# A change to a kernel

A Trainium2 kernel in Tile. Each change is traced through the code before it is run; then its result is given, and at the end why.

## The kernel

This version passes the check below. Parts that the changes do not touch are left out, as marked.

~~~python
from contextlib import ExitStack
import numpy as np
import concourse.bass as bass
import concourse.tile as tile
from concourse import mybir
from concourse._compat import with_exitstack
from concourse.masks import make_identity
F32 = mybir.dt.float32
BF16 = mybir.dt.bfloat16
I32 = mybir.dt.int32
AF = mybir.ActivationFunctionType
ALU = mybir.AluOpType
AX = mybir.AxisListType
P = 128
B = 16
GB = 4
NG = B // GB
GT = GB * P
D = 128
CH = 512
EPS = 1e-5
NH = 16
DK = 8
NSLOT = 64
LOWEST = -3.0e38
BIG = 2.0**100
PIECE = 1
LAG = 2
COLS = ["hb", "cb", "qb", "kb", "bq2", "bk2", "bq3", "bk3", "ihr", "ihz", "ihn", "hhr", "hhz", "hhn"]
ROWS = [
# ... lines 31 to 33 left out
NROWS = sum(n for _, n in ROWS)
CONSTS = [("hm", 4), ("up", 128), ("lt4", 16), ("lt8", 64), ("lt16", 256)]
NCONSTS = sum(n for _, n in CONSTS)
def offsets(pack):
    at, n = {}, 0
    for name, width in pack:
        at[name] = (n, width)
        n += width
    return at
@with_exitstack
def flamingo(ctx, tc, x_in, ctx_in, mask_in, w1, w2, w3, wslot, wsmall, slots, cols_in, rows_in, consts_in,
             gu0, dn0, gu1, dn1, gu3, dn3, out):
# ... lines 46 to 63 stand in the diff
        a = ap.unsqueeze(axis)
        shape = list(a.shape)
        shape[axis] = n
        return a.to_broadcast(shape)
    def mm(o, l, r, start=True, stop=True):
        nc.tensor.matmul(out=o, lhsT=l, rhs=r, start=start, stop=stop)
    def load(name, src, dtype=F32):
        t = const.tile(list(src.shape), dtype, tag=name, name=name)
# ... lines 72 to 92 stand in the diff
        return t
    def weights_by_head(name, src):
        t = blank(name, [P, 4, P])
        for n in range(2):
            for s in range(2):
                o = t[:, 2 * n + s, :].rearrange("p (i x) -> p i x", i=4)
                a = src[:, n * D + 64 * s:n * D + 64 * s + 64].rearrange("p (j i d) -> p j i d", j=2, i=4)
# ... lines 100 to 116 stand in the diff
    SL = load("slots", slots)
    W3, W3H = load("w3", w3[:, 2 * D:3 * D]), weights_by_head("w3h", w3)
# ... lines 119 to 125 stand in the diff
        return rows[:, at:at + n]
    def col(name):
        i = COLS.index(name)
        return cols[:, i:i + 1]
    def con(name):
        at, n = CON[name]
        return consts[:, at:at + n]
    ident = const.tile([P, P], F32, tag="ident", name="ident")
# ... lines 134 to 144 left out
    tgf = const.tile([P, 4], F32, tag="tgf", name="tgf")
    nc.scalar.activation(tgf[:], row("gf"), AF.Tanh)
    def gated_row(name, gate):
        t = const.tile([P, D], F32, tag="g" + name, name="g" + name)
        nc.vector.tensor_scalar(t[:], row(name), gate, None, ALU.mult)
        return t
    ob1 = gated_row("ob", tgx[:, 1:2])
# ... lines 152 to 191 stand in the diff
        n = o.shape[2]
        p = mm_tile()
        mm(p[:, :n], w, src)
        for j in range(2):
            nc.vector.tensor_scalar(o[:, j, :], p[:, :n], con("hm")[:, j:j + 1], hcol[f"{name}{s}{j}"], ALU.mult, ALU.add)
    def transpose_probs(p, np_, nk):
        pt = split(tr_tile())
        for j in range(4):
            nc.tensor.transpose(pt[:nk, j, :np_], p[:np_, j, :nk], ident[:np_, :np_])
        o = work.tile([P, 4, P], F32, tag="pts", name="pts", bufs=3)
        nc.any.tensor_copy(o[:nk, :, :np_], pt[:nk, :, :np_])
        return o
    def softmax_exp(s, n, scale):
        k = s.shape[2]
        mx = small.tile([P, 4], F32, tag="mx", name="mx")
        nc.vector.tensor_reduce(mx[:, :n], s, AX.X, ALU.max)
        e = work.tile([P, CH], F32, tag="se", name="se")
        e3 = e[:, :n * k].rearrange("p (n k) -> p n k", n=n)
        nc.vector.tensor_tensor(e3, s, bc(mx[:, :n], 2, k), ALU.subtract)
# ... lines 211 to 217 stand in the diff
        vj, vi = bc(v[:], 2, n), bc(v[:], 3, n)
        nc.vector.tensor_tensor(g4, vj, vi, ALU.is_gt)
        nc.vector.tensor_tensor(e4, vj, vi, ALU.is_equal)
        e3 = eq.rearrange("p (t k) -> p t k", t=GB)
        nc.gpsimd.tensor_tensor(e3, e3, bc(lt, 1, GB), ALU.mult)
# ... lines 223 to 238 stand in the diff
        p = split(mm_tile()[:, :GB * n])
        for t in range(GB):
# ... lines 241 to 267 stand in the diff
        pairs = small.tile([P, GB * ngrp, 6], F32, tag="pairs", name="pairs")
        nc.vector.tensor_tensor(pairs[:, :, 0:3], s3[:, :, 0:3], s3[:, :, 1:4], ALU.add)
        nc.vector.tensor_tensor(pairs[:, :, 3:5], s3[:, :, 0:2], s3[:, :, 2:4], ALU.add)
        nc.vector.tensor_tensor(pairs[:, :, 5:6], s3[:, :, 0:1], s3[:, :, 3:4], ALU.add)
        gs = small.tile([P, GB, ngrp], F32, tag="gs", name="gs")
        nc.vector.tensor_reduce(gs[:].rearrange("p t g -> p (t g)"), pairs[:], AX.X, ALU.max)
        gm = earlier_or_greater(gs, ngrp, lt, top_grp, "g" + tag)
        gf = small.tile([P, GB, ngrp], F32, tag="gf", name="gf")
        nc.vector.tensor_scalar(gf[:], gm[:], fill, fill, ALU.mult, ALU.subtract)
        m = small.tile([P, GB, n], F32, tag="m", name="m")
        m3 = m[:].rearrange("p t (g k) -> p (t g) k", g=ngrp)
        flat = lambda a: a[:].rearrange("p t g -> p (t g)")
        nc.vector.tensor_tensor(m3, s3, bc(flat(gm), 2, n // ngrp), ALU.mult)
        nc.vector.tensor_tensor(m3, m3, bc(flat(gf), 2, n // ngrp), ALU.add)
        if topk == 8:
            sel, _ = top8(m, n, tag)
        else:
# ... lines 285 to 296 stand in the diff
        if width >= P:
            sides = [(slice(0, P), rows_d[:])]
        else:
            two = rows_d[:].rearrange("(e s) t -> s e t", s=P // width)
            sides = [(slice(i * width, (i + 1) * width), two[i]) for i in range(P // width)]
# ... lines 302 to 373 stand in the diff
    own = blank("own", [P, 4, 32])
    for r in range(4):
        nc.gpsimd.memset(own[:, r, DK * r:DK * r + DK], 1.0)
    perm = work.tile([P, 2, P], F32, tag="pts", name="perm", bufs=3)
    nc.gpsimd.memset(perm[:], 0.0)
    for s in range(2):
# ... lines 380 to 383 left out
    at = COLS.index("bq2")
    pp = tr_tile()
# ... lines 386 to 398 left out
    def values(n, h0, nh, src, bias):
        o = vp[:, 0:n, 24:].rearrange("p t (h x) -> p t h x", h=NH)[:, :, h0:h0 + nh, 0:DK]
        shape = dict(t=n, h=nh)
        nc.vector.tensor_tensor(o, src.rearrange("p (t h d) -> p t h d", **shape),
                                bias.rearrange("p (t h d) -> p t h d", **shape), ALU.add)
    def value(rows, t, h):
        at = 24 + 32 * h - DK * (h % 4)
# ... lines 406 to 424 stand in the diff
        cT = const.tile([P, GT], F32, tag=f"cT{g}", name=f"cT{g}")
        nc.any.tensor_copy(cT[:], pt[:])
        CT.append(cT)
        xn = normed(g)
        ps = split(mm_tile())
        for t in range(GB):
            b = cT[:, t * P:(t + 1) * P]
            mm(ps[:, t, :], b, b)
        sm = work.tile([P, GB, P], F32, tag="pts", name="sm", bufs=3)
        nc.vector.tensor_tensor(sm[:], ps, bc(tri[:], 1, GB), ALU.mult)
        po = split(acc_tile())
        for t in range(GB):
            mm(po[:, t, :], sm[:, t, :], xn[:, t, :])
# ... lines 438 to 445 stand in the diff
        nc.vector.tensor_copy(l[:], p)
# ... lines 447 to 462 stand in the diff
        v = act.tile([P, GB, D], F32, tag="a3", name="v1")
        nc.vector.tensor_tensor(v[:], pv, bc(row("vb"), 1, GB), ALU.add)
        ps = split(mm_tile())
        for t in range(GB):
            b = slice(t * P, (t + 1) * P)
            mm(ps[:, t, :], qT[:, b], kT[:, b])
        e = softmax_exp(ps, GB, float(np.float32(1.0) / np.sqrt(np.float32(D))))
        pn = over_sum(e, P, "sm2", work)
        pts = transpose_probs(pn, P, P)
        po = acc_tile()
        for t in range(GB):
            mm(po[:, t * P:(t + 1) * P], v[:, t, :], pts[:, t, :])
        aT = act.tile([P, GT], F32, tag="oT", name="aT")
        nc.vector.tensor_tensor(aT[:], po[:], qT[:], ALU.add)
        py = split(mm_tile())
# ... lines 478 to 488 stand in the diff
    nc.vector.tensor_reduce(some[:], maskf[:], AX.X, ALU.max)
    anyr = const.tile([P, P], F32, tag="mscale", name="anyr")
    nc.vector.tensor_scalar(anyr[:], ones[:], some[:], None, ALU.mult)
    nc.vector.tensor_scalar(maskf[:], maskf[:], some[:], None, ALU.subtract)
    pp = tr_tile()
    mm(pp[:, 0:P], anyr[:], ident[:])
    someb = const.tile([P, P], F32, tag="mbias", name="someb")
    nc.vector.tensor_copy(someb[:], pp[:, 0:P])
    pp = tr_tile()
    nc.tensor.transpose(pp[:, 0:P], maskf[:], ident[:])
    mbT = const.tile([P, P], BF16, tag="mbT", name="mbT")
    nc.vector.tensor_scalar(mbT[:], pp[:, 0:P], BIG, None, ALU.mult)
    mb = const.tile([P, P], BF16, tag="mb", name="mb")
    nc.vector.tensor_scalar(mb[:], maskf[:], BIG, None, ALU.mult)
    identb = const.tile([P, P], BF16, tag="identb", name="identb")
    nc.vector.tensor_copy(identb[:], ident[:])
    bvr = const.tile([P, GB, D], F32, tag="bvr", name="bvr")
# ... lines 506 to 516 stand in the diff
            nc.vector.scalar_tensor_tensor(split(qT[:, s, :]), split(p), hcol[f"bq2{s}"], bc(someb[:], 1, GB),
                                           ALU.add, ALU.mult)
            keys_by_head(kTm[:, s], W2H[:, 2 + s, :], CT[g][:], "bk2", s)
        pv = mm_tile()
        for t in range(GB):
            mm(pv[:, t * P:(t + 1) * P], CT[g][:, t * P:(t + 1) * P], w(W2, 0))
        values(GB, 0, NH, pv[:], bvr)
        oT = act.tile([P, GT], F32, tag="oT", name="oT2")
        for t in range(GB):
# ... lines 526 to 537 left out
            pt = tr_tile()
# ... lines 539 to 542 left out
            for i in range(4):
                nc.tensor.matmul(out=split(ps[i]), lhsT=identb[:], rhs=bc(mbT[:], 1, 4), start=True, stop=False,
                                 skip_group_check=True)
            for s in range(2):
                for j in range(2):
                    for i in range(4):
# ... lines 549 to 559 stand in the diff
        for t in range(GB):
            mm(py[:, t, :], oT[:, t * P:(t + 1) * P], w(W2, 1))
        add_gated(g, py, tgx[:, 2:3])
    S = const.tile([NSLOT, D], F32, tag="S", name="S")
    nc.vector.tensor_scalar(S[:], SL[:, 0:D], SL[:, D:D + 1], None, ALU.mult)
    w2T, b1 = SL[:, D + 1:D + 1 + NSLOT], SL[:, D + 1 + NSLOT:D + 2 + NSLOT]
# ... lines 566 to 568 left out
    pp = mm_tile()
# ... lines 570 to 572 left out
    pp = mm_tile()
# ... lines 574 to 576 left out
    pp = tr_tile()
    nc.tensor.transpose(pp[:, :NSLOT], S[:], ident[:NSLOT, :NSLOT])
    hsT = const.tile([P, NSLOT], F32, tag="hsT", name="hsT")
    nc.vector.tensor_copy(hsT[:], pp[:, :NSLOT])
    pp = mm_tile()
    for i in range(3):
        mm(pp[:, i * NSLOT:(i + 1) * NSLOT], w(WS, 3 + i), hsT[:])
# ... lines 584 to 597 stand in the diff
        mm(ph[:NSLOT, :], w1a, xnT[:])
        hT = act.tile([NSLOT, GT], F32, tag="a0", name="hTs")
        nc.scalar.activation(hT[:], ph[:NSLOT, :], AF.Gelu, bias=c1[:])
# ... lines 601 to 611 stand in the diff
            mm(pi4[:, 0, t, :], xn[:, t, :], alpha[:, t, :])
            mm(pi4[:, 1, t, :], ones[:], alpha[:, t, :])
        wg = work.tile([P, 2, N4], F32, tag="se", name="wg")
        ws, giT = wg[:, 0, :], wg[:, 1, :]
        nc.vector.tensor_scalar(ws, pi[:, N4:], 1e-8, None, ALU.add)
        nc.vector.reciprocal(ws, ws)
        nc.vector.tensor_tensor(giT, pi[:, :N4], ws, ALU.mult)
        prz, pn = mm_tile(), mm_tile()
# ... lines 620 to 646 stand in the diff
            b = slice(t * P, (t + 1) * P)
            mm(po[:, b], sv[:, t, :], alT[:, b])
        oT = act.tile([P, GT], F32, tag="oT", name="oT")
        nc.any.tensor_copy(oT[:], po[:])
        py = split(mm_tile())
        for t in range(GB):
            mm(py[:, t, :], oT[:, t * P:(t + 1) * P], w(WS, 7))
        add_gated(g, py, tgf[:, 2:3])
    HALF = P // 2
    bv3r = const.tile([P, GB + 2, 64], F32, tag="bv3r", name="bv3r")
# ... lines 657 to 670 stand in the diff
        nc.scalar.activation(qa, p[:], AF.Identity, bias=hcol["bq30"])
        p = mm_tile()
        mm(p[:, :G2], W3H[:, 1, :], xnT[:, 0:GT:2])
        nc.scalar.activation(qb, p[:, :G2], AF.Identity, bias=hcol["bq31"])
        keys_by_head(ka, W3H[:, 2, :], CT[g][:], "bk3", 0)
        keys_by_head(kb, W3H[:, 3, :], even, "bk3", 1)
# ... lines 677 to 683 left out
        oa = act.tile([P, 2, P], F32, tag="oT", name="oa3")
        ob = act.tile([P, 2, HALF], F32, tag="a0", name="ob3")
        for p in range(2):
# ... lines 687 to 695 left out
            pt = tr_tile()
# ... lines 697 to 699 left out
            nc.vector.tensor_tensor(qa[:, pb], pt[:, 0:2 * P], qa[:, pb], ALU.add)
            ps = [mm_tile() for _ in range(4)]
            for u in range(2):
                b = slice((2 * p + u) * P, (2 * p + u + 1) * P)
                for j in range(2):
                    for i in range(4):
# ... lines 706 to 716 stand in the diff
        for p in range(2):
            for u in range(2):
                b = slice((2 * p + u) * HALF, (2 * p + u + 1) * HALF)
                for i in range(4):
                    rr = slice(32 * i, 32 * i + 32)
                    nc.tensor.matmul(out=ps[i][u * HALF:(u + 1) * HALF, p], lhsT=qb[rr, b], rhs=kb[rr, :, b],
# ... lines 723 to 725 left out
        pt = tr_tile()
# ... lines 727 to 729 left out
        ps = [mm_tile()[:, 0:G2].rearrange("p (a k) -> p a k", a=4) for _ in range(4)]
        for p in range(2):
            for j in range(2):
                for u in range(2):
                    b = slice((2 * p + u) * HALF, (2 * p + u + 1) * HALF)
                    for i in range(4):
# ... lines 736 to 748 stand in the diff
        pz = [mm_tile() for _ in range(2)]
        for p in range(2):
            at = slice(p * HALF, (p + 1) * HALF)
            mm(pz[p][:, 0:P], ob[at].rearrange("p u q -> p (u q)"), WO3[at, 1, :])
        z = act.tile([P, 2, D], F32, tag="a1", name="z3")
# ... lines 754 to 780 stand in the diff
    def gate_up(gate, up, more=None):
        parts = []
        for c in range(0, gate.shape[1], CH):
            parts += [gate[:, c:c + CH], up[:, c:c + CH]]
        return cat(parts + list(more or ()))
    def down(*parts):
        a = np.concatenate(parts, axis=0)
        return np.ascontiguousarray(a.reshape(-1, P, D).transpose(1, 0, 2))
# ... lines 789 to 801 left out
    cols = [x1("hb"), x1("cb"), x1("qb"), x1("kb"), x2("bq"), x2("bk"), x3("b_q"), x3("b_k")]
    cols += list(s("gru_bih").reshape(3, D)) + list(s("gru_bhh").reshape(3, D))
    a["cols"] = np.ascontiguousarray(np.stack(cols, axis=1))
    rows = [f("g_xattn"), f("g_ffn"), s("tau"), f("L1_ffn_bias"), f("L3_ffn_gate_bias"), s("b2")]
# ... lines 806 to 808 left out
    up = np.zeros((P, P), np.float32)
    for q in range(P):
        at = max((q + 0.5) * 0.5 - 0.5, 0.0)
# ... lines 812 to 814 left out
    lt = [np.tile(np.tri(n, k=-1, dtype=np.float32).reshape(1, -1), (P, 1)) for n in (4, 8, 16)]
# ... lines 816 to 824 left out
def kernel(**inputs):
# ... lines 826 to 829 left out
    for name, a in _arrays(inputs).items():
        arrays[f"in_{name}"] = np.ascontiguousarray(a)
        args.append(nc.dram_tensor(f"in_{name}", a.shape, mybir.dt.from_np(a.dtype), kind="ExternalInput").ap())
# ... lines 833 to 840 left out
~~~

## The check

Each version is built for the chip and then run in the instruction-level simulator with its race detector on. The run must end, and the outputs must be finite and agree with the reference within bounds. A version can fail by a data race, a semaphore race, a deadlock, NaN or inf, wrong values, a read of memory that it has not written, or a refusal by the build. The simulator fills memory that was never written with NaN and refuses most reads of bytes that still belong to an earlier tile. Tile gives a tile its slot at its first write; tiles of one tag take their slots in the order in which the code first writes them, while other ready work may be reordered; a deadlock over slots is found when the kernel is built. The race detector takes semaphore waits and drains, with what follows from them, as order. Queue order serves between TensorE's matmuls and transposes, except in the row-tile case below; on another engine it does not order a compute instruction's write after an earlier compute instruction's read, whatever the distance. It also counts as data races, when nothing orders them, two engines on one PSUM bank and 32-partition quadrant, reads included; two matmuls from different row tiles of one tiling mode into one bank and quadrant; and two Pool instructions in which different Q7 cores both read or both write the same 16 partitions, the cores being counted from each operand's start partition. A wait on an engine's compute instruction covers its earlier compute instructions. Most reads of SBUF or PSUM bytes last written under another tensor's name are refused, padding included.

## Change 1, to the kernel above

~~~diff
--- before.py
+++ after.py
@@ -46,18 +46,23 @@
     nc = tc.nc
     PSUM = bass.MemoryType.PSUM
     const = ctx.enter_context(tc.tile_pool(name="const", bufs=1))
-    wffn = ctx.enter_context(tc.tile_pool(name="wffn", bufs=1))
+    wffn = ctx.enter_context(tc.tile_pool(name="wffn", bufs=4))
     act = ctx.enter_context(tc.tile_pool(name="act", bufs=2))
     work = ctx.enter_context(tc.tile_pool(name="work", bufs=2))
     small = ctx.enter_context(tc.tile_pool(name="small", bufs=2))
-    ps_mm = ctx.enter_context(tc.tile_pool(name="ps_mm", bufs=6, space=PSUM))
-    ps_acc = ctx.enter_context(tc.tile_pool(name="ps_acc", bufs=2, space=PSUM))
+    ps_mm = ctx.enter_context(tc.tile_pool(name="ps_mm", bufs=4, space=PSUM))
+    ps_one = ctx.enter_context(tc.tile_pool(name="ps_one", bufs=1, space=PSUM))
+    side = ["m"]
+    def tag_of(name):
+        return name + side[0]
+    def one_bank(tag):
+        return ps_one.tile([P, CH], F32, tag=tag, name=tag)
     def mm_tile():
-        return ps_mm.tile([P, CH], F32, tag="mm", name="mm")
+        return one_bank("pu") if side[0] == "x" else ps_mm.tile([P, CH], F32, tag="mm", name="mm")
     def tr_tile():
-        return ps_mm.tile([P, CH], F32, tag="mm", name="tr")
+        return one_bank("pg") if side[0] == "x" else ps_mm.tile([P, CH], F32, tag="mm", name="tr")
     def acc_tile():
-        return ps_acc.tile([P, CH], F32, tag="acc", name="acc")
+        return one_bank("acc" if side[0] == "x" else "po")
     def split(ap, n=GB):
         return ap.rearrange("p (t d) -> p t d", t=n)
     def bc(ap, axis, n):
@@ -72,21 +77,21 @@
         nc.sync.dma_start(t[:], src)
         return t
     X, C = [], []
-    for g in range(NG):
+    def load_group(g):
         xg = const.tile([P, GB, D], F32, tag=f"x{g}", name=f"x{g}")
         nc.sync.dma_start(xg[:], x_in[g * GB:(g + 1) * GB].rearrange("b s d -> s b d"))
         X.append(xg)
         cg = act.tile([P, GB, D], F32, tag="oT", name="cg")
         nc.sync.dma_start(cg[:], ctx_in[g * GB:(g + 1) * GB].rearrange("b s d -> s b d"))
         C.append(cg)
-        if g == 0:
-            rows = const.tile([P, NROWS], F32, tag="rows", name="rows")
-            nc.sync.dma_start(rows[:], rows_in.to_broadcast([P, NROWS]))
-            consts = load("consts", consts_in)
-            wsm = load("wsmall", wsmall)
-            cols = load("cols", cols_in)
-            at = dict(offsets(CONSTS))["up"][0]
-            nc.sync.dma_start(consts[P // 2:, at:at + P], consts_in[:P // 2, at:at + P])
+    load_group(0)
+    rows = const.tile([P, NROWS], F32, tag="rows", name="rows")
+    nc.sync.dma_start(rows[:], rows_in.to_broadcast([P, NROWS]))
+    consts = load("consts", consts_in)
+    wsm = load("wsmall", wsmall)
+    cols = load("cols", cols_in)
+    at = dict(offsets(CONSTS))["up"][0]
+    nc.sync.dma_start(consts[P // 2:, at:at + P], consts_in[:P // 2, at:at + P])
     def blank(name, shape):
         t = const.tile(shape, F32, tag=name, name=name)
         nc.gpsimd.memset(t[:], 0.0)
@@ -100,17 +105,27 @@
                 for j in range(2):
                     nc.sync.dma_start(o[:, :, DK * j:DK * j + DK], a[:, j])
         return t
-    def load_ffn(name, gu, dn):
-        tg = wffn.tile(list(gu.shape), F32, tag="gu", name="gu" + name)
-        td = wffn.tile(list(dn.shape), F32, tag="dn", name="dn" + name)
-        half = gu.shape[1] // 2
-        nc.sync.dma_start(tg[:, :half], gu[:, :half])
-        nc.sync.dma_start(tg[:, half:], gu[:, half:])
-        nc.sync.dma_start(td[:], dn)
-        return tg, td
-    GU0, DN0 = load_ffn("0", gu0, dn0)
+    def load_ffn(name, gu, dn, nk, shared):
+        parts, where = [], []
+        routed = nk - shared
+        if shared:
+            t = wffn.tile([P, shared, 3, P], F32, tag="ws", name="ws" + name, bufs=1)
+            for a in range(2):
+                nc.sync.dma_start(t[:, :, a], gu[:, (2 * routed + a * shared) * P:(2 * routed + (a + 1) * shared) * P]
+                                  .rearrange("p (k f) -> p k f", f=P))
+            nc.sync.dma_start(t[:, :, 2], dn[:, routed:])
+            where += [(t[:, k], routed + k) for k in range(shared)]
+        for k0 in range(0, routed, 4):
+            t = wffn.tile([P, 3, CH], F32, tag="wq", name="wq" + name)
+            nc.sync.dma_start(t[:, 0:2], gu[:, 2 * k0 * P:2 * (k0 + 4) * P].rearrange("p (a f) -> p a f", a=2))
+            nc.sync.dma_start(t[:, 2], dn[:, k0:k0 + 4].rearrange("p k d -> p (k d)"))
+            where += [(t[:, :, k * P:(k + 1) * P], k0 + k) for k in range(4)]
+        return where
+    load_group(1)
+    FW = {0: load_ffn("0", gu0, dn0, 16, 0)}
     W1 = load("w1", w1)
-    GU1, DN1 = load_ffn("1", gu1, dn1)
+    for g in range(2, NG):
+        load_group(g)
     mask_i = load("mask", mask_in, I32)
     W2, W2H = load("w2", w2[:, 2 * D:]), weights_by_head("w2h", w2)
     WS = load("wslot", wslot)
@@ -119,7 +134,6 @@
     WO3 = const.tile([P, 2, D], F32, tag="wo3", name="wo3")
     for u in range(2):
         nc.sync.dma_start(WO3[u * P // 2:(u + 1) * P // 2], w3[:, 3 * D:].rearrange("(s p) d -> p s d", s=2))
-    GU3, DN3 = load_ffn("3", gu3, dn3)
     ROW, CON = offsets(ROWS), offsets(CONSTS)
     def row(name):
         at, n = ROW[name]
@@ -152,40 +166,40 @@
     ob2 = gated_row("bo2", tgx[:, 2:3])
     obs = gated_row("bos", tgf[:, 2:3])
     ob3 = gated_row("bo3", tgx[:, 3:4])
-    def transposed(src, tag, pool):
+    def transposed(src, tag, pool, bufs):
         pt = tr_tile()
         for t in range(GB):
             nc.tensor.transpose(pt[:, t * P:(t + 1) * P], src[:, t, :], ident[:])
-        o = pool.tile([P, GT], F32, tag=tag, name=tag)
+        o = pool.tile([P, GT], F32, tag=tag, name=tag, bufs=bufs)
         nc.any.tensor_copy(o[:], pt[:])
         return o
     def normed(g):
         x = X[g]
-        st = small.tile([P, GB, 6], F32, tag="st", name="st")
-        mv = small.tile([P, GB, 2], F32, tag="mv", name="mv")
+        st = small.tile([P, GB, 6], F32, tag=tag_of("st"), name="st")
+        mv = small.tile([P, GB, 2], F32, tag=tag_of("mv"), name="mv")
         for t in range(GB):
             nc.vector.bn_stats(st[:, t, :], x[:, t, :])
         for t in range(GB):
             nc.vector.bn_aggr(mv[:, t, :], st[:, t, :])
-        ve = small.tile([P, GB], F32, tag="ve", name="ve")
+        ve = small.tile([P, GB], F32, tag=tag_of("ve"), name="ve")
         nc.vector.tensor_scalar(ve[:], mv[:, :, 1], EPS, None, ALU.add)
-        rs = small.tile([P, GB], F32, tag="rs", name="rs")
+        rs = small.tile([P, GB], F32, tag=tag_of("rs"), name="rs")
         nc.gpsimd.tensor_tensor(rs[:], ve[:], neghalf[:], ALU.pow)
-        xn = act.tile([P, GB, D], F32, tag="xn", name="xn")
+        xn = act.tile([P, GB, D], F32, tag=tag_of("xn"), name="xn", bufs=1 if side[0] == "x" else 2)
         for t in range(GB):
             nc.vector.tensor_scalar(xn[:, t, :], x[:, t, :], mv[:, t, 0:1], rs[:, t:t + 1], ALU.subtract, ALU.mult)
         return xn
     def normed_T(g):
         xn = normed(g)
-        return xn, transposed(xn, "xnT", xnT_pool)
+        return xn, transposed(xn, tag_of("xnT"), act, 2 if side[0] == "x" else 1)
     def add_gated(g, y, gate):
         nc.vector.scalar_tensor_tensor(X[g][:], y, gate, X[g][:], ALU.mult, ALU.add)
     def add_row(g, r):
         nc.gpsimd.tensor_tensor(X[g][:], X[g][:], bc(r[:], 1, GB), ALU.add)
-    def linear_T(w, src, tag, bias):
+    def linear_T(w, src, tag, bias, bufs=None):
         p = mm_tile()
         mm(p[:], w, src[:])
-        o = act.tile([P, GT], F32, tag=tag, name=tag)
+        o = act.tile([P, GT], F32, tag=tag, name=tag, bufs=bufs)
         nc.scalar.activation(o[:], p[:], AF.Identity, bias=bias)
         return o
     def keys_by_head(o, w, src, name, s):
@@ -211,7 +225,7 @@
         nc.scalar.activation(e3, e3, AF.Exp, scale=scale)
         return e3
     def earlier_or_greater(v, n, lt, k, tag):
-        both = act.tile([P, 2, GB * n * n], F32, tag="kTm", name="rank_in")
+        both = act.tile([P, 2, GB * n * n], F32, tag="rank_in", name="rank_in", bufs=1)
         gt, eq = both[:, 0, :], both[:, 1, :]
         g4 = gt.rearrange("p (t i j) -> p t i j", t=GB, i=n)
         e4 = eq.rearrange("p (t i j) -> p t i j", t=GB, i=n)
@@ -223,16 +237,16 @@
         nc.gpsimd.tensor_tensor(gt, gt, eq, ALU.add)
         rank = small.tile([P, GB, n], F32, tag="rank", name="rank")
         nc.vector.tensor_reduce(rank[:], g4, AX.X, ALU.add)
-        sel = small.tile([P, GB, n], F32, tag="sel", name="sel")
+        sel = small.tile([P, GB, n], F32, tag=tag_of("sel"), name="sel", bufs=2 if side[0] == "x" else 1)
         nc.vector.tensor_scalar(sel[:], rank[:], float(k), None, ALU.is_lt)
         return sel
     def top8(v, n, tag):
-        m8 = small.tile([P, GB, 8], F32, tag="m8", name="m8")
-        rep = small.tile([P, GB, n], F32, tag="rep", name="rep")
+        m8 = small.tile([P, GB, 8], F32, tag=tag_of("m8"), name="m8")
+        rep = small.tile([P, GB, n], F32, tag=tag_of("rep"), name="rep", bufs=2 if side[0] == "x" else 1)
         for t in range(GB):
             nc.vector.max(out=m8[:, t, :], in_=v[:, t, :])
             nc.vector.match_replace(out=rep[:, t, :], in_to_replace=m8[:, t, :], in_values=v[:, t, :], imm_value=LOWEST)
-        sel = small.tile([P, GB, n], F32, tag="sel", name="sel")
+        sel = small.tile([P, GB, n], F32, tag=tag_of("sel"), name="sel", bufs=2 if side[0] == "x" else 1)
         nc.vector.tensor_tensor(sel[:], rep[:], v[:], ALU.not_equal)
         return sel, m8
     def logits_of(xnT, w, n):
@@ -241,27 +255,28 @@
             mm(p[:, t, :], xnT[:, t * P:(t + 1) * P], w)
         return p
     def over_sum(v, n, tag, pool, eps=None, times=None):
-        s = small.tile([P, GB], F32, tag="sum", name="sum")
+        s = small.tile([P, GB], F32, tag=tag_of("sum"), name="sum")
         nc.vector.tensor_reduce(s[:], v[:], AX.X, ALU.add)
         if eps is not None:
             nc.vector.tensor_scalar(s[:], s[:], eps, None, ALU.add)
-        r = small.tile([P, GB], F32, tag="rsum", name="rsum")
+        r = small.tile([P, GB], F32, tag=tag_of("rsum"), name="rsum")
         nc.vector.reciprocal(r[:], s[:])
         if times is not None:
             nc.vector.tensor_scalar(r[:], r[:], times, None, ALU.mult)
-        o = pool.tile([P, GB, n], F32, tag=tag, name=tag)
+        o = pool.tile([P, GB, n], F32, tag=tag, name=tag, bufs=1 if tag == "combs" else 2)
         nc.vector.tensor_tensor(o[:], v[:], bc(r[:], 2, n), ALU.mult)
         return o
-    def softmax_selected(l, top, sel, n, tag, pool):
-        e = small.tile([P, GB, n], F32, tag="sme", name="sme")
+    def softmax_selected(l, top, sel, n, tag):
+        e = small.tile([P, GB, n], F32, tag=tag_of("sme"), name="sme", bufs=2 if side[0] == "x" else 1)
         nc.vector.tensor_tensor(e[:], l[:], bc(top, 2, n), ALU.subtract)
         nc.scalar.activation(e[:], e[:], AF.Exp)
         nc.vector.tensor_tensor(e[:], e[:], sel[:], ALU.mult)
-        return over_sum(e, n, "combs" if pool is act else "comb", pool)
-    def grouped_route(xnT, w, bias, n, ngrp, top_grp, lt, fill, topk, tag):
+        return over_sum(e, n, "combs" if side[0] == "m" else "comb", act)
+    def grouped_route(xnT, w, bias, n, ngrp, top_grp, lt, fill, topk, tag, times):
         p = logits_of(xnT, w, n)
         sc = small.tile([P, GB, n], F32, tag="sc", name="sc")
-        nc.scalar.activation(sc[:], p, AF.Sigmoid)
+        nc.scalar.activation(sc[:], p, AF.Tanh, scale=0.5)
+        nc.vector.tensor_scalar(sc[:], sc[:], 0.5, 0.5, ALU.mult, ALU.add)
         s = small.tile([P, GB, n], F32, tag="s", name="s")
         nc.vector.tensor_tensor(s[:], sc[:], bc(bias, 1, GB), ALU.add)
         s3 = s[:].rearrange("p t (g k) -> p (t g) k", g=ngrp)
@@ -285,12 +300,12 @@
             sel = earlier_or_greater(m, n, con("lt16"), topk, tag)
         tw = small.tile([P, GB, n], F32, tag="tw", name="tw")
         nc.vector.tensor_tensor(tw[:], sc[:], sel[:], ALU.mult)
-        return over_sum(tw, n, "comb", xnT_pool, eps=1e-20, times=2.5)
-    def spread(comb, ne, width):
+        return over_sum(tw, n, "comb", act, eps=1e-20, times=times)
+    def spread(comb, ne, width, tag):
         pt = tr_tile()
         for t in range(GB):
             nc.tensor.transpose(pt[:ne, t * P:(t + 1) * P], comb[:, t, :], ident[:])
-        cT = work.tile([ne, GT], F32, tag="se", name="combT")
+        cT = work.tile([ne, GT], F32, tag="yT", name="combT", bufs=1)
         nc.any.tensor_copy(cT[:], pt[:ne, :])
         rows_d = dram.tile([ne, GT], F32, tag="combD", name="combD")
         nc.sync.dma_start(rows_d[:], cT[:])
@@ -302,72 +317,65 @@
         out = []
         n = sides[0][1].shape[0]
         for e0 in range(0, n, PIECE):
-            cb = bcast.tile([P, PIECE, GT], F32, tag="cb", name="cb")
+            cb = bcast.tile([P, PIECE, GT], F32, tag=tag, name="cb")
             for part, src in sides:
                 k = part.stop - part.start
                 nc.sync.dma_start(cb[part], src[e0:e0 + PIECE].unsqueeze(0).to_broadcast([k, PIECE, GT]))
             out.append(cb)
         return out
-    chain = []
-    def in_turn(ins):
+    def in_turn(chain, ins):
         if chain:
             tc.add_manual_dep(ins.ins, chain[-1].name,
                               mybir.DependencyInfo(mybir.DependencyClass.NoSync, mybir.DependencyReason.DATA),
                               reason="in_turn")
         chain[:] = [ins.ins]
-    def ffn(todo, GU, DN, ne, width, shared, gate, done=None):
-        nk = (ne * width + shared) // P
+    def ffn(g, xnT, cbs, FW, ne, width, gate, tanh, wide, halfway):
         routed = ne * width // P
         per = max(width // P, 1)
-        def columns(k):
+        chain, behind = [], []
+        nk = len(FW)
+        def down():
+            n, w, h = behind.pop(0)
+            in_turn(chain, nc.tensor.matmul(out=acc[:], lhsT=w[:, 2], rhs=h[:], start=n == 0, stop=n == nk - 1))
+        acc = acc_tile()
+        for n, (w, k) in enumerate(FW):
+            if n == nk // 2 and halfway is not None:
+                halfway()
+            if wide and n % 2:
+                pg, pu = (ps_mm.tile([P, CH], F32, tag="mm", name="mm") for _ in range(2))
+            else:
+                pg, pu = one_bank("pg"), one_bank("pu")
+            in_turn(chain, nc.tensor.matmul(out=pg[:], lhsT=w[:, 0], rhs=xnT[:], start=True, stop=True))
+            in_turn(chain, nc.tensor.matmul(out=pu[:], lhsT=w[:, 1], rhs=xnT[:], start=True, stop=True))
+            sg = work.tile([P, CH], F32, tag="sg", name="sg", bufs=3)
+            h = work.tile([P, CH], F32, tag="h", name="h", bufs=3)
+            if tanh:
+                nc.scalar.activation(sg[:], pg[:], AF.Tanh, scale=0.5)
+                nc.vector.scalar_tensor_tensor(sg[:], sg[:], 1.0, pg[:], ALU.add, ALU.mult)
+            else:
+                nc.scalar.activation(sg[:], pg[:], AF.Silu)
+            if tanh and k >= routed:
+                nc.vector.scalar_tensor_tensor(h[:], sg[:], 0.5, pu[:], ALU.mult, ALU.mult)
+            else:
+                nc.vector.tensor_tensor(h[:], sg[:], pu[:], ALU.mult)
             if k < routed:
-                at = 2 * CH * (k // 4) + P * (k % 4)
-                return at, at + CH
-            at = 2 * ne * width + P * (k - routed)
-            return at, at + shared
-        def finish(g, acc):
-            yT = work.tile([P, GT], F32, tag="sm2", name="yT")
-            nc.any.tensor_copy(yT[:], acc[:])
-            pt = split(tr_tile())
-            for t in range(GB):
-                nc.tensor.transpose(pt[:, t, :], yT[:, t * P:(t + 1) * P], ident[:])
-            add_gated(g, pt, gate)
-            if done is not None:
-                done(g)
-        chain.clear()
-        behind = []
-        def down():
-            g, k, h, acc = behind.pop(0)
-            in_turn(nc.tensor.matmul(out=acc[:], lhsT=DN[:, k, :], rhs=h[:], start=k == 0, stop=k == nk - 1))
-            if k == nk - 1:
-                finish(g, acc)
-        cbs = {0: spread(todo[0][1], ne, width)}
-        for g, (xnT, _) in enumerate(todo):
-            acc = acc_tile()
-            for k in range(nk):
-                if k == nk // 2 and g + 1 < len(todo):
-                    cbs[g + 1] = spread(todo[g + 1][1], ne, width)
-                ag, au = columns(k)
-                pg, pu = mm_tile(), mm_tile()
-                in_turn(nc.tensor.matmul(out=pg[:], lhsT=GU[:, ag:ag + P], rhs=xnT[:], start=True, stop=True))
-                in_turn(nc.tensor.matmul(out=pu[:], lhsT=GU[:, au:au + P], rhs=xnT[:], start=True, stop=True))
-                sg = work.tile([P, CH], F32, tag="sg", name="sg", bufs=3)
-                nc.scalar.activation(sg[:], pg[:], AF.Silu)
-                h = work.tile([P, CH], F32, tag="h", name="h", bufs=3)
-                nc.vector.tensor_tensor(h[:], sg[:], pu[:], ALU.mult)
-                if k < routed:
-                    e = k // per
-                    hw = work.tile([P, CH], F32, tag="hT", name="hw", bufs=3)
-                    nc.gpsimd.tensor_tensor(hw[:], h[:], cbs[g][e // PIECE][:, e % PIECE, :], ALU.mult)
-                    h = hw
-                behind.append((g, k, h, acc))
-                if len(behind) > LAG:
-                    down()
+                e = k // per
+                hw = work.tile([P, CH], F32, tag="hT", name="hw", bufs=3)
+                nc.gpsimd.tensor_tensor(hw[:], h[:], cbs[e // PIECE][:, e % PIECE, :], ALU.mult)
+                h = hw
+            behind.append((n, w, h))
+            if len(behind) > LAG:
+                down()
         while behind:
             down()
+        yT = work.tile([P, GT], F32, tag="yT", name="yT", bufs=1)
+        nc.any.tensor_copy(yT[:], acc[:])
+        pt = split(tr_tile())
+        for t in range(GB):
+            nc.tensor.transpose(pt[:, t, :], yT[:, t * P:(t + 1) * P], ident[:])
+        add_gated(g, pt, gate)
     dram = ctx.enter_context(tc.tile_pool(name="dram", bufs=4, space=bass.MemoryType.DRAM))
     bcast = ctx.enter_context(tc.tile_pool(name="bcast", bufs=7))
-    xnT_pool = ctx.enter_context(tc.tile_pool(name="xnT", bufs=NG))
     VB = 24 + NH * 32
     vp = blank("vp", [P, GB, VB])
     mp = blank("mp", [P, 8, P])
@@ -406,19 +414,19 @@
         return vp[rows, t, at:at + 32]
     def maxima(mp, i, src, n, k):
         nc.vector.tensor_reduce(mp[:, 0:n, 32 * i + 16:32 * i + 18], src, AX.X, ALU.max)
-    def weighted(heads, r, first, last):
+    def weighted(chain, heads, r, first, last):
         for po, jj, vcols, pts, rows in heads:
-            in_turn(nc.tensor.matmul(out=po[32 * jj:32 * jj + 32, 0, :], lhsT=vcols, rhs=pts, start=first, stop=last,
+            in_turn(chain, nc.tensor.matmul(out=po[32 * jj:32 * jj + 32, 0, :], lhsT=vcols, rhs=pts, start=first, stop=last,
                                      skip_group_check=True))
         for po, jj, vcols, pts, rows in heads:
-            in_turn(nc.tensor.matmul(out=po[32 * jj:32 * jj + 32, 1, :], lhsT=own[rows, r, :], rhs=pts, start=False,
+            in_turn(chain, nc.tensor.matmul(out=po[32 * jj:32 * jj + 32, 1, :], lhsT=own[rows, r, :], rhs=pts, start=False,
                                      stop=last, skip_group_check=True))
     def over_weights(o, po, n):
         rc = work.tile([P, P], F32, tag="rcw", name="rcw")
         nc.vector.reciprocal(rc[:, :n], po[:, 1, :])
         nc.vector.tensor_tensor(o, po[:, 0, :], rc[:, :n], ALU.mult)
     CT = []
-    for g in range(NG):
+    def linear_attention(g):
         pt = tr_tile()
         for t in range(GB):
             nc.tensor.transpose(pt[:, t * P:(t + 1) * P], C[g][:, t, :], ident[:])
@@ -438,8 +446,7 @@
         y = work.tile([P, GB, D], F32, tag="se", name="y0")
         nc.vector.tensor_tensor(y[:], po, xn[:], ALU.add)
         add_gated(g, y[:], tgx[:, 0:1])
-    todo = []
-    for g in range(NG):
+    def route_0(g):
         _, xnT = normed_T(g)
         p = logits_of(xnT, wsm[:, 0:8], 8)
         l = small.tile([P, GB, 8], F32, tag="l0", name="l0")
@@ -447,16 +454,15 @@
         sel = earlier_or_greater(l, 8, con("lt8"), 2, "0")
         top = small.tile([P, GB], F32, tag="top0", name="top0")
         nc.vector.tensor_reduce(top[:], l[:], AX.X, ALU.max)
-        todo.append((xnT, softmax_selected(l, top[:], sel, 8, "0", xnT_pool)))
-    ffn(todo, GU0, DN0, 8, 256, 0, tgf[:, 0:1])
+        return xnT, spread(softmax_selected(l, top[:], sel, 8, "0"), 8, 256, "cb")
     w = lambda W, i: W[:, i * D:(i + 1) * D]
-    for g in range(NG):
+    def attention_1(g):
         _, xnT = normed_T(g)
         add_row(g, ob1)
         hT = linear_T(w(W1, 0), xnT, "a0", bias=col("hb"))
         cfT = linear_T(w(W1, 1), CT[g], "a1", bias=col("cb"))
         qT = linear_T(w(W1, 2), hT, "qT", bias=col("qb"))
-        kT = linear_T(w(W1, 3), cfT, "kTm", bias=col("kb"))
+        kT = linear_T(w(W1, 3), cfT, "kTm", bias=col("kb"), bufs=1)
         pv = split(mm_tile())
         for t in range(GB):
             mm(pv[:, t, :], cfT[:, t * P:(t + 1) * P], w(W1, 4))
@@ -478,11 +484,10 @@
         for t in range(GB):
             mm(py[:, t, :], aT[:, t * P:(t + 1) * P], w(W1, 5))
         add_gated(g, py, tgx[:, 1:2])
-    todo = []
-    for g in range(NG):
+    def route_1(g):
         _, xnT = normed_T(g)
-        todo.append((xnT, grouped_route(xnT, wsm[:, 8:24], row("r1b"), 16, 4, 2, con("lt4"), 1.0, 4, "1")))
-    ffn(todo, GU1, DN1, 16, 128, 256, tgf[:, 1:2])
+        comb = grouped_route(xnT, wsm[:, 8:24], row("r1b"), 16, 4, 2, con("lt4"), 1.0, 4, "1", 1.25)
+        return xnT, spread(comb, 16, 128, "cb")
     maskf = const.tile([P, P], F32, tag="maskf", name="maskf")
     nc.vector.tensor_scalar(maskf[:], mask_i[:], 0.0, None, ALU.not_equal)
     some = const.tile([P, 1], F32, tag="some", name="some")
@@ -506,11 +511,11 @@
     nc.vector.tensor_copy(bvr[:], bc(row("bv2"), 1, GB))
     bvr = bvr[:].rearrange("p t d -> p (t d)")
     scale8 = float(np.float32(1.0 / np.sqrt(DK)))
-    for g in range(NG):
+    def attention_2(g):
         _, xnT = normed_T(g)
         add_row(g, ob2)
         qT = act.tile([P, 2, GT], F32, tag="qT", name="qT2")
-        kTm = act.tile([P, 2, 2, GT], F32, tag="kTm", name="kTm2")
+        kTm = act.tile([P, 2, 2, GT], F32, tag="kTm", name="kTm2", bufs=1)
         for s in range(2):
             p = mm_tile()
             mm(p[:], W2H[:, s, :], xnT[:])
@@ -549,11 +554,12 @@
                         rr = slice(32 * i, 32 * i + 32)
                         nc.tensor.matmul(out=split(ps[i])[:, 2 * s + j, :], lhsT=kTm[rr, s, j, b], rhs=qT[rr, s, b],
                                          start=False, stop=True, skip_group_check=True)
-            po = ps_acc.tile([P, CH], F32, tag="acc", name="po")[:, 0:2 * P].rearrange("p (i q) -> p i q", i=2)
+            po = acc_tile()[:, 0:2 * P].rearrange("p (i q) -> p i q", i=2)
+            chain = []
             for i in range(4):
                 pts = work.tile([P, 4, P], F32, tag="pts", name="pts", bufs=3)
                 nc.scalar.activation(pts[:], split(ps[i]), AF.Exp, scale=scale8)
-                weighted([(po, jj, value(slice(0, P), t, 4 * jj + i), pts[:, jj, :], slice(0, P)) for jj in range(4)],
+                weighted(chain, [(po, jj, value(slice(0, P), t, 4 * jj + i), pts[:, jj, :], slice(0, P)) for jj in range(4)],
                          i, i == 0, i == 3)
             over_weights(oT[:, b], po, P)
         py = split(mm_tile())
@@ -584,14 +590,16 @@
     gh = const.tile([P, 3, NSLOT], F32, tag="gh", name="gh")
     for i, (one, two) in enumerate((("ihr", "hhr"), ("ihz", "hhz"))):
         nc.vector.tensor_scalar(gh[:, i, :], pp[:, i * NSLOT:(i + 1) * NSLOT], col(one), col(two), ALU.add, ALU.add)
-    nc.vector.tensor_scalar(gh[:, 2, :], pp[:, 2 * NSLOT:3 * NSLOT], col("hhn"), None, ALU.add)
+    nc.vector.tensor_scalar(gh[:, 2, :], pp[:, 2 * NSLOT:3 * NSLOT], col("hhn"), 0.5, ALU.add, ALU.mult)
     rtau = const.tile([P, 1], F32, tag="rtau", name="rtau")
     nc.vector.tensor_scalar(rtau[:], row("tau"), -1.0, None, ALU.mult)
     nc.vector.tensor_tensor(rtau[:], rtau[:], row("tau"), ALU.max)
     nc.vector.tensor_scalar(rtau[:], rtau[:], 0.1, None, ALU.add)
     nc.vector.reciprocal(rtau[:], rtau[:])
+    hsTh = const.tile([P, NSLOT], F32, tag="hsTh", name="hsTh")
+    nc.vector.tensor_scalar(hsTh[:], hsT[:], 0.5, None, ALU.mult)
     N4 = GB * NSLOT
-    for g in range(NG):
+    def slots_2(g):
         xn, xnT = normed_T(g)
         add_row(g, obs)
         ph = mm_tile()
@@ -601,11 +609,11 @@
         pl = split(mm_tile()[:, :N4])
         for t in range(GB):
             mm(pl[:, t, :], hT[:, t * P:(t + 1) * P], w2T)
-        l = small.tile([P, GB, NSLOT], F32, tag="ls", name="ls")
+        l = small.tile([P, GB, NSLOT], F32, tag="ls", name="ls", bufs=1)
         nc.vector.tensor_tensor(l[:], pl, bc(row("b2"), 1, GB), ALU.add)
         nc.vector.tensor_scalar(l[:], l[:], rtau[:], None, ALU.mult)
         sel, m8 = top8(l, NSLOT, "s")
-        alpha = softmax_selected(l, m8[:, :, 0], sel, NSLOT, "s", act)
+        alpha = softmax_selected(l, m8[:, :, 0], sel, NSLOT, "s")
         pi = mm_tile()
         pi4 = pi[:].rearrange("p (i t s) -> p i t s", i=2, t=GB)
         for t in range(GB):
@@ -620,27 +628,27 @@
         for i in range(2):
             mm(prz[:, i * N4:(i + 1) * N4], w(WS, i), giT)
         mm(pn[:, :N4], w(WS, 2), giT)
-        rz = work.tile([P, 2 * N4], F32, tag="sg", name="rz", bufs=3)
+        rz = work.tile([P, 2 * N4], F32, tag="sm2", name="rz")
         nc.vector.tensor_tensor(rz[:].rearrange("p (i t s) -> p i t s", i=2, t=GB),
                                 prz[:].rearrange("p (i t s) -> p i t s", i=2, t=GB), bc(gh[:, 0:2, :], 2, GB), ALU.add)
-        nc.scalar.activation(rz[:], rz[:], AF.Sigmoid)
+        nc.scalar.activation(rz[:], rz[:], AF.Tanh, scale=0.5)
         ns = work.tile([P, 2, N4], F32, tag="sm2", name="ns")
         n, sn = ns[:, 0, :], ns[:, 1, :]
-        nc.gpsimd.tensor_tensor(split(n), split(rz[:, :N4]), bc(gh[:, 2, :], 1, GB), ALU.mult)
+        nc.vector.scalar_tensor_tensor(split(n), split(rz[:, :N4]), 1.0, bc(gh[:, 2, :], 1, GB), ALU.add, ALU.mult)
         nc.vector.scalar_tensor_tensor(n, pn[:, :N4], col("ihn"), n, ALU.add, ALU.add)
         nc.scalar.activation(n, n, AF.Tanh)
-        nc.gpsimd.tensor_tensor(split(sn), bc(hsT[:], 1, GB), split(n), ALU.subtract)
-        nc.gpsimd.tensor_tensor(sn, sn, rz[:, N4:], ALU.mult)
+        nc.vector.scalar_tensor_tensor(split(sn), split(n), -0.5, bc(hsTh[:], 1, GB), ALU.mult, ALU.add)
+        nc.vector.scalar_tensor_tensor(sn, rz[:, N4:], 1.0, sn, ALU.add, ALU.mult)
         nc.gpsimd.tensor_tensor(sn, sn, n, ALU.add)
         pv = split(mm_tile())
         for t in range(GB):
             mm(pv[:NSLOT, t, :], sn[:, t * NSLOT:(t + 1) * NSLOT], w(WS, 6))
-        sv = work.tile([NSLOT, GB, D], F32, tag="h", name="sv", bufs=3)
+        sv = act.tile([NSLOT, GB, D], F32, tag="a1", name="sv")
         nc.vector.tensor_tensor(sv[:], pv[:NSLOT], bc(row("bvs")[:NSLOT], 1, GB), ALU.add)
         pt = tr_tile()
         for t in range(GB):
             nc.tensor.transpose(pt[:NSLOT, t * P:(t + 1) * P], alpha[:, t, :], ident[:])
-        alT = work.tile([NSLOT, GT], F32, tag="hT", name="alT", bufs=3)
+        alT = act.tile([NSLOT, GT], F32, tag="a3", name="alT")
         nc.any.tensor_copy(alT[:], pt[:NSLOT, :])
         po = acc_tile()
         for t in range(GB):
@@ -657,14 +665,14 @@
     nc.vector.tensor_copy(bv3r[:, 0:GB], bc(row("bv3")[:, 0:64], 1, GB))
     nc.vector.tensor_copy(bv3r[:, GB:], bc(row("bv3")[:, 64:128], 1, 2))
     bv3r = bv3r[:].rearrange("p t d -> p (t d)")
-    for g in range(NG):
+    def attention_3(g):
         _, xnT = normed_T(g)
         add_row(g, ob3)
         even = CT[g][:, 0:GT:2]
         G2 = GT // 2
         qT = act.tile([P, 3 * G2], F32, tag="qT", name="qT3")
         qa, qb = qT[:, 0:GT], qT[:, GT:]
-        kTm = act.tile([P, 2, 3 * G2], F32, tag="kTm", name="kTm3")
+        kTm = act.tile([P, 2, 3 * G2], F32, tag="kTm", name="kTm3", bufs=1)
         ka, kb = kTm[:, :, 0:GT], kTm[:, :, GT:]
         p = mm_tile()
         mm(p[:], W3H[:, 0, :], xnT[:])
@@ -706,11 +714,12 @@
                         rr = slice(32 * i, 32 * i + 32)
                         nc.tensor.matmul(out=split(ps[i])[:, 2 * u + j, :], lhsT=ka[rr, j, b], rhs=qa[rr, b],
                                          start=True, stop=True)
-            po = ps_acc.tile([P, CH], F32, tag="acc", name="po")[:, 0:2 * P].rearrange("p (i q) -> p i q", i=2)
+            po = acc_tile()[:, 0:2 * P].rearrange("p (i q) -> p i q", i=2)
+            chain = []
             for i in range(4):
                 pts = work.tile([P, 4, P], F32, tag="pts", name="pts", bufs=3)
                 nc.scalar.activation(pts[:], split(ps[i]), AF.Exp, scale=scale8)
-                weighted([(po, jj, value(slice(0, P), 2 * p + jj // 2, 4 * (jj % 2) + i), pts[:, jj, :], slice(0, P))
+                weighted(chain, [(po, jj, value(slice(0, P), 2 * p + jj // 2, 4 * (jj % 2) + i), pts[:, jj, :], slice(0, P))
                           for jj in range(4)], i, i == 0, i == 3)
             over_weights(oa[:, p, :], po, P)
         ps = [mm_tile()[:, 0:G2].rearrange("p (p2 j k) -> p p2 j k", p2=2, j=2) for _ in range(4)]
@@ -736,13 +745,13 @@
                         rr = slice(32 * i, 32 * i + 32)
                         nc.tensor.matmul(out=ps[i][u * HALF:(u + 1) * HALF, 2 * p + j, :], lhsT=kb[rr, j, b],
                                          rhs=qb[rr, b], start=True, stop=True)
-        po = [ps_acc.tile([P, CH], F32, tag="acc", name="po")[:, 0:P].rearrange("p (i q) -> p i q", i=2)
-              for _ in range(2)]
+        po = [t[:, 0:P].rearrange("p (i q) -> p i q", i=2) for t in (acc_tile(), mm_tile())]
+        chain = []
         for i in range(4):
             pts = work.tile([P, 4, P], F32, tag="pts", name="pts", bufs=3)
             nc.scalar.activation(pts[:, :, 0:HALF], ps[i], AF.Exp, scale=scale8)
-            sides = [slice(u * HALF, (u + 1) * HALF) for u in range(2)]
-            weighted([(po[u], jj, value(sides[u], jj // 2, 8 + 4 * (jj % 2) + i), pts[sides[u], jj, 0:HALF], sides[u])
+            halves = [slice(u * HALF, (u + 1) * HALF) for u in range(2)]
+            weighted(chain, [(po[u], jj, value(halves[u], jj // 2, 8 + 4 * (jj % 2) + i), pts[halves[u], jj, 0:HALF], halves[u])
                       for jj in range(4) for u in range(2)], i, i == 0, i == 3)
         for u in range(2):
             over_weights(ob[:, u, :], po[u], HALF)
@@ -754,27 +763,58 @@
         for p in range(2):
             nc.any.tensor_copy(z[:, p, :], pz[p][:, 0:P])
         py = [mm_tile()[:, 0:2 * P].rearrange("p (p2 d) -> p p2 d", p2=2) for _ in range(2)]
-        chain.clear()
+        chain = []
         for p in range(2):
             for u in range(2):
                 at = slice(u * HALF, (u + 1) * HALF)
-                in_turn(nc.tensor.matmul(out=py[u][:, p, :], lhsT=oa[at, p, :], rhs=WO3[at, 0, :], start=p == 0,
+                in_turn(chain, nc.tensor.matmul(out=py[u][:, p, :], lhsT=oa[at, p, :], rhs=WO3[at, 0, :], start=p == 0,
                                          stop=False, skip_group_check=True))
         for p in range(2):
             for u in range(2):
                 at = slice(u * HALF, (u + 1) * HALF)
-                in_turn(nc.tensor.matmul(out=py[u][:, p, :], lhsT=con("up")[at, :], rhs=z[at, p, :], start=False,
+                in_turn(chain, nc.tensor.matmul(out=py[u][:, p, :], lhsT=con("up")[at, :], rhs=z[at, p, :], start=False,
                                          stop=True, skip_group_check=True))
-        chain.clear()
         xv = X[g][:].rearrange("p (p2 u) d -> p p2 u d", u=2)
         for u in range(2):
             nc.vector.scalar_tensor_tensor(xv[:, :, u, :], py[u], tgx[:, 3:4], xv[:, :, u, :], ALU.mult, ALU.add)
-    todo = []
+    def route_3(g):
+        _, xnT = normed_T(g)
+        times = 1.25 if g == 0 else 2.5
+        comb = grouped_route(xnT, wsm[:, 24:56], row("r3b"), 32, 8, 4, con("lt8"), 0.0, 8, "3", times)
+        return xnT, spread(comb, 32, 64, "cb")
+    routed = {}
+    def route(layer, g):
+        if g == NG:
+            layer, g = {0: 1, 1: 3, 3: None}[layer], 0
+        if layer is None:
+            return
+        if (layer, g) == (1, 0):
+            FW[1] = load_ffn("1", gu1, dn1, 18, 2)
+        if (layer, g) == (3, 0):
+            FW[3] = load_ffn("3", gu3, dn3, 17, 1)
+        routed[layer, g] = {0: route_0, 1: route_1, 3: route_3}[layer](g)
+    def experts(layer, g, **how):
+        ne, width, gate = {0: (8, 256, tgf[:, 0:1]), 1: (16, 128, tgf[:, 1:2]), 3: (32, 64, tgf[:, 3:4])}[layer]
+        side[0] = "x"
+        ffn(g, *routed.pop((layer, g)), FW[layer], ne, width, gate, halfway=lambda: route(layer, g + 1), **how)
+        side[0] = "m"
+    linear_attention(0)
+    side[0] = "x"
+    route(0, 0)
+    side[0] = "m"
+    for g in range(1, NG):
+        linear_attention(g)
     for g in range(NG):
-        _, xnT = normed_T(g)
-        todo.append((xnT, grouped_route(xnT, wsm[:, 24:56], row("r3b"), 32, 8, 4, con("lt8"), 0.0, 8, "3")))
-    ffn(todo, GU3, DN3, 32, 64, 128, tgf[:, 3:4],
-        lambda g: nc.sync.dma_start(out[g * GB:(g + 1) * GB].rearrange("b s d -> s b d"), X[g][:]))
+        experts(0, g, tanh=False, wide=False)
+        attention_1(g)
+    for g in range(NG):
+        experts(1, g, tanh=True, wide=False)
+        attention_2(g)
+        slots_2(g)
+        attention_3(g)
+    for g in range(NG):
+        experts(3, g, tanh=g == 0, wide=g > 0)
+        nc.sync.dma_start(out[g * GB:(g + 1) * GB].rearrange("b s d -> s b d"), X[g][:])
 def _arrays(i):
     f = lambda name: np.asarray(i[name])
     cat = lambda parts: np.ascontiguousarray(np.concatenate(parts, axis=1))
~~~

### Trace

1. Hunks in order.
- Pools: `wffn` bufs 4; PSUM becomes `mm` x4 plus single banks `pg`, `pu`, `acc`, `po`; `side` picks tags.
- `load_group`: groups 0, 1 loaded early, 2 and 3 after `W1`; `cg` keeps tag `oT` (2 slots).
- `load_ffn`: per-4-expert `wq` tiles [P,3,512] in 4 slots, shared experts in `ws` (1 slot).
- `normed`, `transposed`, `top8`, `over_sum` and the like: per-side tags; `xnTm` 1 slot, `xnTx` 2, `rank_in` 1, `kTm` 1, `combs` 1, `comb` 2.
- `grouped_route`: Sigmoid becomes Tanh with an affine, `times` passed in.
- `spread`: `cT` moves to tag `yT` (1 slot); `cb` keeps 7 slots.
- `ffn`: one group per call, `halfway` issues the next route, Tanh form of Silu.
- Layers become functions; `chain` is local; `slots_2` moves to Tanh, `rz` to `sm2`, `sv` to `a1`, `alT` to `a3`.
- `attention_3` last phase: `po` is `(acc_tile(), mm_tile())`.
- Driver interleaves experts and attention.

2. PSUM count: 4 + 4 single banks = 8, which fits the 8 banks per partition.

3. Does `po[1]` from `mm_tile()` in `attention_3` find a slot? Four `ps` tiles hold all four `mm` slots. `po[1]` is first written by `weighted` at i = 0, after `activation(pts[:, :, 0:HALF], ps[i], ...)` for i = 0, which is the only printed reader of `ps[0]`. That read frees a slot, and it needs only a `pts` slot (3). No cycle. `pz` and `py`: `pz` needs `ob`, which comes after `over_weights` has released `po[1]`, so four slots suffice. In `attention_2`, lines 526 to 542 are left out; there `ps` (four) and `pt` share four slots. The printed order in `attention_3` has `pt` consumed into `qa` before the second `ps` set is written. Whether the first `ps` set is fully read before `pt` is written lies in the left-out lines.

4. Side x banks: `logits_of` uses `pu`, `spread` and `transposed` use `pg`. In `halfway` at n = 8, the `pg`/`pu` of n = 7 are read by `sg` and `h` without reference to later code. The route's `pt` is copied to `xnTx` (second slot; group g holds the first). These all release.

5. The `cb` slots. `spread` for layer 0: width 256, `n` = 8, PIECE 1, so 8 `cb` tiles in 7 slots. In `experts(0, 0)`, `per` = 2, so `cb` e is read at n = 2e, 2e+1. At n = 8 the halfway route writes 8 tiles for g = 1, while e = 4..7 of g = 0 are live: three of the new tiles fit at once, and the rest wait on reads at n = 9..15 and in the next call. Those reads depend only on older tiles of the tag, which were written first. The eighth waits on e = 0 of g = 1, read at n = 0, 1 of the next call. That call needs `acc`, freed by the `yT` copy of g = 0. The `yT` slot was held by `combT`, released by `dma_start(rows_d[:], cT[:])`, which precedes the `cb` DMAs. Ready work may be reordered, so a waiting DMA does not pin the sync queue. Closed.

6. The `wq` slots across layers. Layer 0 holds 4 tiles, used by all groups. `route(0, 4)` at n = 8 of `experts(0, 3)` loads layer 1: `ws` free, 4 `wq` tiles wait for layer 0's tiles, whose last reads are in this same call (n up to 15 and the trailing `down()`). Layer 3 at n = 9 of `experts(1, 3)`: `ws` and `wq` wait on that call likewise. The rest of the call needs none of the new tiles, so the waits end.

7. Does the early route see a finished X? `route(0, 4)` becomes `route_1(0)`, after `attention_1(0)` in program order. `route_1(g+1)` follows all `attention_1`. `route_3(0)` comes in `experts(1, 3)`, after `attention_3(0)`. `route_3(1..3)` follow the whole layer-1 loop. Data order matches the old code per group.

8. `cg` on `oT`: C[2], C[3] wait for `linear_attention(0)`, `(1)` to read C[0], C[1]. Later `oT` tiles come after `linear_attention(3)` reads. Shared `vp`, `mp`: `attention_3` writes heads' value columns, `attention_2` rewrites all NH heads; the padding columns stay zero by `0:DK`. The `mp` handling at lines 526 to 537 and 677 to 699 is left out; with the interleave, `attention_2(1)` now follows `attention_3(0)` on `mp`. `maxima` writes columns `32*i+16:32*i+18` for rows 0:n of the slice it is given in both; which older maxima a call leaves, and how those are read, is not printed.

9. Weight indices. Layer 0: k0 = 12 reads `gu[:, 3072:4096]`, a = 0 gate, a = 1 up, matching the old `at, at + CH`. Layer 1: routed = 16, shared a = 0 at columns 4096:4352, a = 1 at 4352:4608; old: `2*ne*width + P*(k-routed)` and `+ shared` (256). Equal. `t[:, k]` is [P,3,P], so `w[:, 2]` is `dn[:, 16+k]`. Layer 3: 4096:4224, 4224:4352, matching shared 128. `start=n == 0` marks the first issued `down`. `dn[:, k0:k0+4]` merges k and d, contiguous in the DRAM layout.

10. Tanh forms. sigmoid(x) = 0.5·tanh(x/2) + 0.5, as coded for `sc`. `sg = (tanh + 1)·pg` = 2·silu. Layer 1 routed: times 1.25 x 2 = 2.5; shared: 0.5 factor. Layer 3: g = 0 has tanh and 1.25, g > 0 Silu and 2.5. GRU: `(rz+1)·gh2` with `gh2` halved gives r·ghn; `sn = -0.5n + 0.5hs`, times `(z'+1)` gives z(hs − n), plus n. Exact identities. Rounding differences could flip a top-k tie, a small risk.

11. Legality and banks. `scalar_tensor_tensor(sg, sg, 1.0, pg)` has one PSUM input; ScalarE's read of `pg` precedes it through `sg`. The following `h` reads `pu`. The Trainium skill's page "PSUM — Partial Sum Buffer" counts two engines on one bank and quadrant as a collision; here the VectorE read waits on `sg`. `po[0]` and `po[1]` are separate tiles, so the two row halves stay in separate banks. The broadcast second inputs are 3-D SBUF patterns starting at partition 0.

12. Tag lifetimes on side m. `sm2`: `rz` and `ns` live together, two slots. `kTm` 1 slot: `kT`, `kTm2`, `kTm3` never overlap. `xnTm` 1 slot: each is dead before the next `normed_T`. `sv` on `a1`, `alT` on `a3` have two slots each. `rank` uses `rank_in`, one call at a time; `gm` and `sel` share `selx`, two slots.

13. SBUF per partition: `wffn` falls from 18 + 9 = 27 KiB to 24 + 3 = 27 KiB. `kTm` 16 to 8, `rank_in` +8, `xnT` pool 8 + comb 2 to 6 + 1, `xnx` +2, `yT` +2, `combs` −1, small about −1. Net growth is about 3 to 4 KiB; the total cannot be formed because `ROWS` and input shapes are left out.

14. Weighing. No certain fault appears in the printed lines. Possible ones, in order of meeting: space at build, a slot cycle on four `mm` banks in unprinted lines, stale `mp` values. The riskiest new access is `po[1]` taking an `mm` slot while four `ps` are live, closed by `activation(pts[:, :, 0:HALF], ps[i], ...)` at i = 0 preceding its first write. The forecast is a pass.

Verdict before the run: it passes the check (chance of passing: 62 in 100).

### Result

The version passed the check. It also gave the right result on a Trainium2 chip.

## Why change 1 passed

A near version failed with a data race:

~~~text
PsumBankConflict: PSUM bank conflict (core 0): PE WRITE(po_3123) and the earlier PE WRITE(po_3123) both use PSUM bank 4, partitions 0-31, and nothing orders them: the earlier instruction is PE instruction #1097 and engine PE is only synchronized with PE instructions through #1092. PSUM collision: two Tensor Engine matmuls from different row tiles (stationary operands at SBUF partitions 0 and 64, tiling mode 64x32) write the same PSUM bank quadrant (partitions 0-31 and 0-31) without ordering. The PE array runs different row tiles of one tiling mode concurrently; on trn2 this is NRT error 1004 (PSUM_COLLISION) at 4 or more fp32 columns per matmul and silently wrong sums at 1-2 columns.
[cut]
~~~

From that version to this one (the hunks that bear on the fault; 3 others are left out):

~~~diff
--- before.py
+++ after.py
@@ -746,12 +746,11 @@
                         nc.tensor.matmul(out=ps[i][u * HALF:(u + 1) * HALF, 2 * p + j, :], lhsT=kb[rr, j, b],
                                          rhs=qb[rr, b], start=True, stop=True)
-        two = acc_tile()[:, 0:2 * P].rearrange("p (u i q) -> p u i q", u=2, i=2)
-        po = [two[:, u] for u in range(2)]
+        po = [t[:, 0:P].rearrange("p (i q) -> p i q", i=2) for t in (acc_tile(), mm_tile())]
         chain = []
         for i in range(4):
             pts = work.tile([P, 4, P], F32, tag="pts", name="pts", bufs=3)
             nc.scalar.activation(pts[:, :, 0:HALF], ps[i], AF.Exp, scale=scale8)
-            sides = [slice(u * HALF, (u + 1) * HALF) for u in range(2)]
-            weighted(chain, [(po[u], jj, value(sides[u], jj // 2, 8 + 4 * (jj % 2) + i), pts[sides[u], jj, 0:HALF], sides[u], u == 0)
+            halves = [slice(u * HALF, (u + 1) * HALF) for u in range(2)]
+            weighted(chain, [(po[u], jj, value(halves[u], jj // 2, 8 + 4 * (jj % 2) + i), pts[halves[u], jj, 0:HALF], halves[u])
                       for jj in range(4) for u in range(2)], i, i == 0, i == 3)
         for u in range(2):
~~~

The tightest place is the last phase of `attention_3`. With four `mm` banks and a single `po` bank, the two accumulators that used to take the two `acc` slots needed a new home. `weighted` alternates `u` = 0 and 1, whose stationary operands start at partitions 0 and 64, and both write `po[u][32 * jj:32 * jj + 32]`, the same quadrant.

The rule is in the Trainium skill's page "PSUM — Partial Sum Buffer": matmuls from different row tiles must not write one bank at the same time. The message agrees with the page. The line `for t in (acc_tile(), mm_tile())` gives each half its own tile and so its own bank, as `for _ in range(2)` did in the earlier kernel.

The near version cut both halves from one tile, `po = [two[:, u] for u in range(2)]`. Its message names two PE writes of `po_3123` to bank 4, partitions 0-31, from operands at partitions 0 and 64 in mode 64x32: `u` = 0 and 1 at `jj` = 0, since only this phase gives `po` matmuls whose operands start at partition 64. `in_turn` adds only a `NoSync` edge, which is not a wait, and no printed line of the near version adds one.

The borrowed `mm` slot is freed once `activation(pts[:, :, 0:HALF], ps[i], ...)` has read `ps[0]`.

The trace in hindsight. Steps 11 and 3 decided it: separate tiles keep the row halves in separate banks, and reading `ps[0]` frees a slot for `po[1]`.

Step 5 counted `cb` only for layer 0 (8 tiles); layers 1 and 3 write 16 each into 7 slots, unchecked there and settled by the build.

In step 13 the `wffn` figures hold on recount: `wq` is 4 x 6 = 24 KiB, `ws` is 2 x 3 x 128 x 4 B = 3 KiB, the old `gu` 4608 x 4 B = 18 KiB and the old `dn` 18 x 128 x 4 B = 9 KiB, so `wffn` stays at 27 KiB and does not fall. Its "Net growth is about 3 to 4 KiB" is false: the items it lists add up to about −1 KiB, so there is no net growth.

Step 1 is wrong to call the `wq` tiles "per-4-expert": each holds four 128-column chunks, which are two experts in layer 0, four in layer 1 and eight in layer 3.

Steps 3, 8 and 13 rested on left-out lines; the pass settles slots, `mp` and space.

To carry over. When PSUM pools shrink and accumulators are rehoused, check that matmuls of one tiling mode whose stationary operands start at different row tiles and write the same quadrant still target different PSUM tiles, unless a wait or an explicit drain orders them; a `NoSync` chain does not separate them. Then check that the borrowed slot is freed by a read that does not depend on the new tile.
